# A change to a kernel

A Trainium2 kernel in raw Bass. Each change is traced through the code before it is run; then its result is given, and at the end why.

## The inputs

From the reference program:

~~~python
kernel_name = 'mk_decoder_preln_d1_seqx_r8_495d3c'
~~~

The reference program's inputs, by name, type and shape:

~~~text
x: float32 [4, 256, 256]
ctx_512: float32 [4, 256, 64]
L0_attn_Wqkv: float32 [768, 256]
L0_attn_Wout: float32 [256, 256]
L0_xattn_Wq: float32 [64, 64]
L0_xattn_Wk: float32 [64, 64]
L0_xattn_gamma_raw: float32 []
L0_ffn_gate_w: float32 [256, 64]
L0_ffn_bias: float32 [64]
L0_ffn_w_gate: float32 [64, 256, 96]
L0_ffn_w_up: float32 [64, 256, 96]
L0_ffn_w_down: float32 [64, 96, 256]
L0_ffn_ws_gate: float32 [256, 96]
L0_ffn_ws_up: float32 [256, 96]
L0_ffn_ws_down: float32 [96, 256]
~~~

## The kernel

This version passes the check below. Parts that the changes do not touch are left out, as marked.

~~~python
from contextlib import ExitStack
import numpy as np
import concourse.bass as bass
from concourse import mybir
F32 = mybir.dt.float32
BF16 = mybir.dt.bfloat16
I32 = mybir.dt.int32
ALU = mybir.AluOpType
ACT = mybir.ActivationFunctionType
AX = mybir.AxisListType.X
P = 128
B, S, E = 4, 256, 256
T = B * S
NT = T // P
TPB = S // P
H, D = 16, 16
# ... lines 17 to 19 left out
NE, KE, FF = 64, 6, 96
NG, KG = 8, 4
CAP = 2 * (2 * 128 * KE // NE)
CP = 64
SCALE = 2.5
NP = NE // 2
EPG = 8
PPG = EPG // 2
NSM = NE // EPG
# ... lines 29 to 41 stand in the diff
NEG = -1e30
TERMS_Q = (0, 0, 0, 1, 1, 2)
TERMS_K = (0, 1, 2, 0, 1, 0)
KT = len(TERMS_Q) * D
HPC = P // D
# ... lines 47 to 55 left out
S_UNITS = [("S", 0, 0), ("S", 0, 1), ("S", 1, 0), ("S", 1, 1), ("S", 1, 2), ("S", 1, 3)]
T_UNITS = [("T", 1, 0), ("T", 0, 0), ("T", 0, 1), ("T", 1, 1), ("T", 0, 2), ("T", 0, 3)]
# ... lines 58 to 61 left out
NORMS = []
# ... lines 63 to 77 left out
AREAS["gen"] += [("pos", NG2 - 1)]
AREAS["proj"] += [("sd", 1)]
# ... lines 80 to 86 stand in the diff
        def sb(name, shape, dt=F32):
            return ctx.enter_context(nc.sbuf_tensor(name, shape, dt))
        def pb(name, shape):
            return ctx.enter_context(nc.psum_tensor(name, shape, F32))
        def sem(name):
            return ctx.enter_context(nc.semaphore(name))
        res = sb("res", [P, NT, E])
        rows = sb("rows", [P, NT, ROW])
        x3 = rows[:, :, 0:E]
        meta = rows[:, :, E:ROW].rearrange("p t (e v) -> p t e v", v=2)
        x3T = sb("x3T", [P, 2, T])
        adj = sb("adj", [P, NT, S])
        ring = sb("ring", [P, RA, 2, 2, 2, FF])
        ring_dn = sb("ring_dn", [P, RA, 2, E])
        identf = sb("identf", [P, P])
        identb = sb("identb", [P, P], BF16)
        tri = sb("tri", [P, P], BF16)
        ones = sb("ones", [P, P], BF16)
# ... lines 105 to 110 left out
        keep = sb("keep", [P, 4, NE])
        mv = sb("mv", [P, 3, TPB, 2])
        st6 = sb("st6", [P, TPB, 6])
        rstd = sb("rstd", [P, 3, TPB])
        srs = sb("srs", [P, TPB])
        gam = sb("gam", [P, 4])
# ... lines 117 to 123 stand in the diff
            n = int(np.prod(shape))
            words = n if dt != BF16 else (n + 1) // 2
            a = arena[:, at[phase]:at[phase] + words]
            at[phase] += words
            if dt != F32:
                a = a.bitcast(dt)
            names = "abcde"[:len(shape)]
            if len(shape) > 1:
                a = a.rearrange(f"p ({' '.join(names)}) -> p {' '.join(names)}",
                                **{k: v for k, v in zip(names[1:], shape[1:])})
            return a
        AT = "attention"
        wqkv = cut(AT, 2, 3 * E)
        cosb = cut(AT, S)
        sinb = cut(AT, S)
        xn = cut(AT, 2, TPB, E)
# ... lines 140 to 151 stand in the diff
        kst = [cut(AT, H, S, dt=BF16), kst1, late[:, 1]]
        vaug = cut(AT, 3, TPB, H, 32)
# ... lines 154 to 157 left out
        prob = cut(AT, 6, 1024)
        oT = cut(AT, 4, S)
        otok = cut(AT, TPB, E)
        onT = cut(AT, 2, S)
        rec = cut(AT, TPB, H)
        mix = otok
# ... lines 164 to 168 left out
        MO = "moe"
# ... lines 170 to 184 left out
        selb = cut(MO, 2 * NT - 1, NE, dt=BF16)
        wsel = cut(MO, NT, NE)
        wsum = cut(MO, NT)
        kept = cut(MO, NT, NE)
        goal = cut(MO, NT, NE)
# ... lines 190 to 210 stand in the diff
        fin = cut(MO, NZ, E)
        unit = pb("unit", [P, 2, 1024])
        proj = pb("proj", [P, 1024])
        gen = pb("gen", [P, 512])
        outp = pb("outp", [P, 512])
# ... lines 216 to 222 stand in the diff
        z_zeroed = sem("z_zeroed")
        ring_in = [sem(f"ring_in{i}") for i in range(RP)]
        slots_in = [sem(f"slots_in{i}") for i in range(NX)]
# ... lines 226 to 229 left out
        full = {a: sem(f"{a}_full") for a in AREAS}
        free = {"gen": sem("gen_free"), "proj": sem("proj_free"), "out": sem("out_free"),
                "unit": [sem("unit_free0"), sem("unit_free1")]}
# ... lines 233 to 244 stand in the diff
        index_ready = sem("index_ready")
        xt_full, xt_free, gu_full, act_ready, hid_ready, ht_full, ht_free, y_full, y_free = (
            sem(n) for n in ("xt_full", "xt_free", "gu_full", "act_ready", "hid_ready", "ht_full", "ht_free",
                             "y_full", "y_free"))
        fin_ready = sem("fin_ready")
        def filled(eng, area, name):
            eng.wait_ge(full[area], nth(area, name) + 1)
        def emptied(eng, area, name):
            n = nth(area, name)
            if area == "unit":
                eng.wait_ge(free["unit"][n % 2], n // 2 + 1)
            else:
                eng.wait_ge(free[area], n + 1)
        def unit_free(name):
            return free["unit"][nth("unit", name) % 2]
        def unit_at(name):
# ... lines 261 to 270 stand in the diff
        @block.sync
        def _(sp):
# ... lines 273 to 284 left out
            sp.dma_start(wsgu[:, :, :], ws_gu.rearrange("(c p) n -> p c n", p=P)).then_inc(moe_in, 16)
            sp.dma_start(wsdn[:, :], ws_dn).then_inc(moe_in, 16)
            sp.dma_start(biasb[:, :], bias.to_broadcast((P, NE))).then_inc(moe_in, 16)
# ... lines 288 to 320 stand in the diff
                        zv = z_dram.rearrange("(t p k) n -> t p k n", p=P, k=8)
                        for t in range(NT):
# ... lines 323 to 328 stand in the diff
                    ring_fill(p)
            def slots(g):
                if g >= NX:
                    sp.wait_ge(xt_full, PPG * (g - NX + 1))
                    sp.wait_ge(index_ready, g - NX + 1)
# ... lines 334 to 340 stand in the diff
                slots(g)
            for p in range(RP, NP):
                sp.wait_ge(y_full, p - RP + 1)
                ring_fill(p)
                if p % PPG == 0 and p // PPG < NSM:
                    slots(p // PPG)
            for s in range(NY):
                sp.wait_ge(scattered[s], 16 * (NP // NY))
            zv = z_dram.rearrange("(t p k) n -> t p k n", p=P, k=8)
            ov = out.rearrange("(t p) e -> t p e", p=P)
            def rows_in(i):
                t, cols = PIECES[i]
# ... lines 353 to 363 left out
        def _(pe):
# ... lines 365 to 420 left out
            def t_unit(b, key):
                _, kt, u = key
                claim("unit", (key, b))
                w = S - kt * P
                for j in range(1024 // w):
# ... lines 426 to 437 stand in the diff
                for j in range(4):
                    mm(outp[32 * j:32 * j + 32, c0:c0 + S], vaug[:, b % 3, 0, 4 * hg + j, :],
# ... lines 440 to 455 left out
            def units(n):
                def step(b):
# ... lines 458 to 464 stand in the diff
                        s_unit(b, S_UNITS[n])
                    if b >= 1 and n >= 3:
                        pv(b - 1, n - 3)
                return step
            def last_outputs(b):
# ... lines 470 to 531 left out
            def positions(n):
# ... lines 533 to 538 left out
                for j in range(t1):
                    last = mm(gen[:, t0 * NE:t1 * NE], ones[:, :] if j else tri[:, :], sf[:, (NT - 1 - j + t0) * NE:(NT - 1 - j + t1) * NE], start=(j == 0), stop=(j == t1 - 1))
# ... lines 541 to 559 stand in the diff
                    pe.wait_ge(hid_ready, p - 1)
# ... lines 561 to 565 left out
            def hidden(p):
# ... lines 567 to 569 left out
                nc.tensor.transpose(outp[0:FF, 0:P], hid[:, p % 2, :], identf[:, :]).then_inc(ht_full, 1)
            def down(p):
                pe.wait_ge(ht_free, p + 1)
# ... lines 573 to 580 stand in the diff
                   "D1a": adjacency_turned, "D1b": heads_by_token, "D1d": heads_by_dim, "D1e": project_out,
                   "D3a": transpose_x3, "D3b": router, "Sa": shared_in, "Sc": shared_out, "P": positions, **{f"U{n}": units(n) for n in range(6)}}
# ... lines 583 to 606 left out
        def _(sc):
            steps = [0]
            act_fn = nc.scalar.activation
            def link(ins):
                steps[0] += 1
                ins.then_inc(act_step, 1)
                sc.wait_ge(act_step, steps[0])
# ... lines 614 to 616 left out
            def similarity():
                sc.wait_ge(gamma_in, 16)
                act_fn(gam[:, 1:2], gam[:, 0:1], ACT.Sigmoid).then_inc(gamma_sig, 1)
                for u in range(2):
                    filled(sc, "unit", ("sim", u))
# ... lines 622 to 646 stand in the diff
                    filled(sc, "proj", ("otok", b - 1))
                nc.scalar.copy(oT[:, 2 * half:2 * half + 2, :].rearrange("p g s -> p (g s)"), outp[:, :]).then_inc(free["out"], 1)
            def exponentials(n):
                def step(m):
                    if m == 0:
                        return
                    b = m - 1
                    key = T_UNITS[n]
                    filled(sc, "unit", (key, b))
                    if b == 0 and n == 0:
                        filled(sc, "unit", ("sim", 1))
                    if b >= 1 and n == 0:
                        filled(sc, "out", (1, b - 1))
                    act_fn(prob[:, n, :], unit_at((key, b)), ACT.Exp, scale=D ** -0.5).then_inc(unit_free((key, b)), 1)
                    if n == 5:
                        head_outputs(b, 0)
                return step
            def last_outputs(m):
                if m >= 1:
                    head_outputs(m - 1, 1)
            def output_dims(b):
# ... lines 668 to 673 stand in the diff
                filled(sc, "gen", ("lg", b))
                nc.scalar.copy(logit[:, TPB * b:TPB * b + TPB, :], gen[:, 0:TPB * NE].rearrange("p (t e) -> p t e", t=TPB)).then_inc(free["gen"], 1)
            def scores(n):
# ... lines 677 to 681 left out
                act_fn(score[:, tiles, :], logit[:, tiles, :], ACT.Sigmoid).then_inc(score_ready, 1)
            def shared_silu(n):
# ... lines 684 to 696 stand in the diff
                    sc.wait_ge(gu_full, q + 1)
                    if q >= 2:
                        sc.wait_ge(hid_ready, q - 1)
# ... lines 700 to 708 left out
        def _(gp):
            steps = [0]
            def link(ins):
                steps[0] += 1
                ins.then_inc(pool_step, 1)
                gp.wait_ge(pool_step, steps[0])
            pool = nc.gpsimd
            link(pool.memset(cexp[:, 0:1], -0.5))
            link(pool.memset(identf[:, :], 0.0))
            pool.affine_select(out=identf[:, :], in_=identf[:, :], compare_op=ALU.not_equal, fill=1.0,
# ... lines 719 to 739 stand in the diff
                    end = pool.affine_select(out=sel, in_=sel, compare_op=ALU.not_equal, fill=1.0, base=-16 * j,
                                             pattern=[[-1, H], [0, P]], channel_multiplier=1)
                    if j < 2:
                        link(end)
                end.then_inc(const_ready, 1)
# ... lines 745 to 755 stand in the diff
                link(pool.memset(tri[:, :], 1.0))
                link(pool.affine_select(out=tri[:, :], in_=tri[:, :], compare_op=ALU.is_ge, fill=0.0, base=-1,
                                        pattern=[[1, P]], channel_multiplier=-1))
                link(pool.memset(ones[:, :], 1.0))
# ... lines 760 to 767 stand in the diff
                    return
                gp.wait_ge(shuffled, b)
                pool.tensor_tensor(qks, qks, sinb.unsqueeze(1).broadcast_to((P, 4, S)), ALU.mult).then_inc(sin_done, 1)
            def rope_sum(b):
                if b >= 1:
                    gp.wait_ge(sin_done, b + 1)
                    emptied(gp, "proj", ("qk", b))
                    pool.tensor_tensor(qkc, qkc, qks, ALU.add).then_inc(roped, 1)
# ... lines 776 to 809 stand in the diff
                link(pool.memset(epick, 3 * NEG))
                link(pool.memset(cand[:, :, NE:], 3 * NEG))
                pool.memset(selb[:, 0:NT - 1, :], 0.0).then_inc(pick_ready, 1)
            placements = [(t, k) for t in range(NT) for k in range(KE)]
            def place_rows(n):
                if n and len(placements) == NT * KE:
                    gp.wait_ge(blank_out, 16)
                for _ in range(min(n, len(placements))):
                    t, k = placements.pop(0)
                    gp.wait_ge(place_ready, [t0 <= t < t1 for t0, t1 in GROUPS].index(True) + 1)
# ... lines 820 to 840 stand in the diff
                pool.indirect_dma_start(out=z_dram, out_offset=bass.IndirectOffsetOnAxis(ap=rowi[:, p:p + 1], axis=0),
# ... lines 842 to 847 left out
        def _(ve):
            steps = [0]
            v = nc.vector
            def mark(ins):
                steps[0] += 1
                ins.then_inc(dve_step, 1)
                return steps[0]
            def need(n):
                ve.wait_ge(dve_step, n)
            def link(ins):
                need(mark(ins))
            def adjacency():
                rounds = (TOPA - 1) // 8
                col = (TOPA - 1) % 8
                for t in range(0, NT, 2):
                    ve.wait_ge(sim_ready, t // 4 + 1)
                    last = [0, 0]
                    for r in range(rounds + 1):
# ... lines 866 to 870 left out
                        for i in range(2):
                            if r < rounds:
# ... lines 873 to 879 stand in the diff
                        if i == 0:
                            end = mark(ins)
                    ins.then_inc(adj_row, 1)
# ... lines 883 to 889 left out
            def fill(n):
                for _ in range(n):
                    at_tile[0] = max(at_tile[0], next(filler))
            def stats(kind, b, src):
                k = int(kind[2]) - 1
# ... lines 895 to 932 stand in the diff
                if b >= 1:
                    ve.wait_ge(part2, b)
                pv = proj[:, :].rearrange("p (m s) -> p m s", m=4)
                ins = v.stream_shuffle(qks.rearrange("p m s -> p (m s)"), proj[:, :], [i ^ HPC for i in range(32)])
# ... lines 937 to 940 left out
                v.tensor_tensor(qkc, pv, cosb.unsqueeze(1).broadcast_to((P, 4, S)), ALU.mult).then_inc(free["proj"], 1)
# ... lines 942 to 944 left out
            def rope_sum(b):
# ... lines 946 to 949 left out
                v.tensor_tensor(qkc, qkc, qks, ALU.add).then_inc(roped, 1)
# ... lines 951 to 961 stand in the diff
                    if b >= 2:
                        filled(ve, "unit", (T_UNITS[-1], b - 2))
                    v.tensor_copy(nmT, genb[:, 0:S]).then_inc(free["gen"], 1)
            def maxima(i):
                def step(b):
                    if b == B:
                        return
                    key = S_UNITS[i]
                    _, t, u = key
                    n = P * (t + 1)
                    c = 1024 // n
                    filled(ve, "unit", (key, b))
                    v.tensor_reduce(nmax[:, t, c * u:c * u + c], unit_at((key, b)).rearrange("p (h k) -> p h k", k=n), axis=AX,
                                    op=ALU.max, negate=True).then_inc(unit_free((key, b)), 1)
                return step
# ... lines 977 to 989 left out
                v.tensor_tensor(adj_of(b), adj_of(b), gen[:, :].rearrange("p (t e) -> p t e", t=TPB), ALU.add).then_inc(free["gen"], 1)
# ... lines 991 to 998 left out
            def attention_residual(b):
                filled(ve, "gen", ("att", b))
                v.tensor_tensor(rows_of(b), rows_of(b), gen[:, :].rearrange("p (t e) -> p t e", t=TPB), ALU.add).then_inc(free["gen"], 1)
# ... lines 1002 to 1021 stand in the diff
                done = mark(v.tensor_tensor(sbias[:, ts], score[:, ts], biasb[:, :].unsqueeze(1).broadcast_to((P, nt, NE)), ALU.add))
# ... lines 1023 to 1103 left out
                v.tensor_tensor_scan(fl(rank[:, ts]), fl(keep[:, 0:nt, :]), fl(kept[:, ts]), 0.0, ALU.mult, ALU.add).then_inc(free["gen"], 1)
# ... lines 1105 to 1130 left out
                v.tensor_tensor(r, r, of, ALU.add).then_inc(free["proj"] if n else unit_free(("sd", 0)), 1)
            def slot_meta(g):
                ve.wait_ge(slots_in[g % NX], 32 * (g // NX + 1))
                if g == 0:
                    ve.wait_ge(moe_pads, 1)
# ... lines 1136 to 1149 stand in the diff
                if stage == "G":
                    route_some(b)
# ... lines 1152 to 1160 left out
            for p in range(NP + 3):
                if p < NP:
# ... lines 1163 to 1169 stand in the diff
                    if q >= 2:
                        ve.wait_ge(ht_full, q - 1)
                    v.tensor_tensor(hid[:, q % 2, :], act[:, q % 2, :], unit[:, 1, (q % 2) * 512 + FF:(q % 2) * 512 + 2 * FF], ALU.mult).then_inc(hid_ready, 1)
# ... lines 1173 to 1180 left out
            shared_add(1)
            for i, (t, cols) in enumerate(PIECES):
# ... lines 1183 to 1190 stand in the diff
    ang = np.concatenate([ang, ang], axis=-1).T
    sign = np.where(np.arange(D) % 2 == 0, -1.0, 1.0).astype(np.float32)[:, None]
    cos, sin = np.cos(ang).astype(np.float32), (np.sin(ang) * sign).astype(np.float32)
    return np.repeat(cos, HPC, axis=0), np.repeat(sin, HPC, axis=0)
# ... lines 1195 to 1204 left out
    ins = {
        "x": a(x).reshape(T, E),
        "cosT": cos, "sinT": sin,
        "ctxT": a(ctx_512).reshape(T, DC).T,
        "wxT": _np.stack([a(L0_xattn_Wq).T, a(L0_xattn_Wk).T]),
        "wqkvT": _np.concatenate([w.reshape(HPC, 2, D, E).transpose(1, 2, 0, 3).reshape(E, E) for w in wqk] + [a(L0_attn_Wqkv)[2 * E:]]).T,
# ... lines 1211 to 1229 left out
~~~

## The check

Each version is built for the chip and then run in the instruction-level simulator with its race detector on. The run must end, and the outputs must be finite and agree with the reference within bounds. A version can fail by a data race, a semaphore race, a deadlock, NaN or inf, wrong values, a read of memory that it has not written, or a refusal by the build. The simulator fills memory that was never written with NaN and refuses most reads of bytes that still belong to an earlier tile.

## Change 1, to the kernel above

~~~diff
--- before.py
+++ after.py
@@ -29,13 +29,13 @@
 GROUPS = ((0, 4), (4, 6), (6, 8))
 NG2 = len(GROUPS)
 RA = 8
-RP = 16
+RP = 22
 ROW = 3 * E // 2
 SLOTS = NE * CAP
 FAR = 16384
 NX = 4
 NY = 8
-NZ = 4
+NZ = 8
 PIECES = [(t, slice(0, E)) for t in range(NT - 1)] + [(NT - 1, slice(0, E // 2)), (NT - 1, slice(E // 2, E))]
 WARM = 14
 EPS = 1e-5
@@ -80,7 +80,6 @@
 def nth(area, name):
     return AREAS[area].index(name)
 def decoder_kernel(nc, x, cosT, sinT, ctxT, wxT, wqkvT, woT, gamma, gate_w, bias, w_gu, w_dn, ws_gu, ws_dn, out):
-    qk_dram = nc.dram_tensor("qk_parts", [B, 2, 3, P, TPB * S], BF16, kind="Internal").ap()
     slot_dram = nc.dram_tensor("slot_rows", [SLOTS, ROW], F32, kind="Internal").ap()
     z_dram = nc.dram_tensor("expert_rows", [T * 8, E], F32, kind="Internal").ap()
     with ExitStack() as ctx:
@@ -117,7 +116,10 @@
         blank = sb("blank", [P, ROW])
         zero = blank[:, 0:E]
         cexp = sb("cexp", [P, 2])
-        ARENA = 31680
+        shift = sb("shift", [P, 3, TPB])
+        grow = sb("grow", [P, TPB])
+        nmean = sb("nmean", [P, TPB])
+        ARENA = 31744
         arena = sb("arena", [P, ARENA])
         at = {"attention": 0, "moe": 0}
         def cut(phase, *shape, dt=F32):
@@ -140,12 +142,13 @@
         xnT = cut(AT, 2, 2, S)
         qkc = cut(AT, 4, S)
         qks = cut(AT, 4, S)
-        parts = cut(AT, 3, 4, S, dt=BF16)
+        parts = [cut(AT, 3, 4, S, dt=BF16),
+                 ring_dn[:, RA - 6:].rearrange("p r e n -> p (r e n)")[:, 0:6 * S].bitcast(BF16).rearrange("p (j a s) -> p j a s", j=3, a=4)]
         qst1, kst1 = cut(AT, H, S, dt=BF16), cut(AT, H, S, dt=BF16)
         simS = cut(AT, NT, S)
         work = cut(AT, 2, S)
         wo = cut(AT, 2, E)
-        masks = cut(AT, P, dt=BF16)
+        masks, masksT = cut(AT, P, dt=BF16), cut(AT, P, dt=BF16)
         sel = cut(AT, H, P, dt=BF16)
         late = ring[:, RA - 6:].rearrange("p r e c g f -> p (r e c g f)")[:, 0:H * S].bitcast(BF16).rearrange("p (a h s) -> p a h s", a=2, h=H)
         qst = [cut(AT, H, S, dt=BF16), qst1, late[:, 0]]
@@ -190,21 +193,20 @@
         rank = cut(MO, NT, NE)
         top8 = cut(MO, NT, 8)
         place = cut(MO, NT, 8, dt=I32)
-        assert at["moe"] <= 7680
+        assert at[MO] <= 7680
+        xg = arena[:, 0:NX * PPG * ROW].rearrange("p (x q w) -> p x q w", x=NX, q=PPG)
+        at[MO] = NX * PPG * ROW + PPG * (ROW + 4)
+        base = at[MO]
+        ring2 = cut(MO, RP - RA, 2 * 2 * 2 * FF + 2 * E)
         hsh = cut(MO, T)
         ssh = cut(MO, T)
         rowi = cut(MO, NP, dt=I32)
         wslot = cut(MO, NP)
-        xg = cut(MO, NX, PPG, ROW)
-        xg_flat = arena[:, at[MO] - NX * PPG * ROW:at[MO] + PPG * (ROW + 4)]
         xgT = cut(MO, 2, 2, P)
         act = cut(MO, 2, FF)
         hid = cut(MO, 2, FF)
         hidT = cut(MO, 2, P)
         yrow = cut(MO, NY, E)
-        base = at[MO]
-        ring2 = cut(MO, RP - RA, 2, 2, 2 * FF)
-        ring2_dn = cut(MO, RP - RA, 2, E)
         assert at[MO] <= ARENA
         at[MO] = base
         zin = cut(MO, NZ, KE, E)
@@ -216,7 +218,6 @@
         genb = gen[:, :].bitcast(BF16)
         x_in = [sem(f"x_in{b}") for b in range(B)]
         ctx_in, gamma_in, rope_in, wqkv_in, wo_in, moe_in = (sem(n) for n in ("ctx_in", "gamma_in", "rope_in", "wqkv_in", "wo_in", "moe_in"))
-        parts_out = [[sem(f"parts_out{b}_{j}") for j in range(3)] for b in range(B)]
         stack_in = [sem(f"stack_in{b}") for b in range(B)]
         blank_out = sem("blank_out")
         placed = [sem(f"placed{k}") for k in range(KE)]
@@ -233,12 +234,11 @@
         ident_ready, pads_ready, const_ready, order_ready, pick_ready, moe_pads = (
             sem(n) for n in ("ident_ready", "pads_ready", "const_ready", "order_ready", "pick_ready", "moe_pads"))
         zero_ready = sem("zero_ready")
-        gamma_sig = sem("gamma_sig")
-        var_ready, rstd_ready = sem("var_ready"), sem("rstd_ready")
+        gamma_sig, gamma_ready, vaug_ready = sem("gamma_sig"), sem("gamma_ready"), sem("vaug_ready")
+        var_ready, norm_ready, spread_ready = sem("var_ready"), sem("norm_ready"), sem("spread_ready")
         xn_ready, shuffled, sin_done, roped, part0, rest_ready, part1, part2 = (
             sem(n) for n in ("xn_ready", "shuffled", "sin_done", "roped", "part0", "rest_ready", "part1", "part2"))
-        shift_ready, prob_ready, sim_ready, adj_half, adj_row = (
-            sem(n) for n in ("shift_ready", "prob_ready", "sim_ready", "adj_half", "adj_row"))
+        shift_ready, sim_ready, adj_row = (sem(n) for n in ("shift_ready", "sim_ready", "adj_row"))
         x3_ready = sem("x3_ready")
         score_ready, sel_ready, place_ready = sem("score_ready"), sem("sel_ready"), sem("place_ready")
         sh_act = sem("sh_act")
@@ -261,10 +261,12 @@
             return unit[:, nth("unit", name) % 2, :]
         def gate_up_weights(p):
             s = p % RP
-            return ring[:, s].rearrange("p e c g f -> p e c (g f)") if s < RA else ring2[:, s - RA]
+            if s < RA:
+                return ring[:, s].rearrange("p e c g f -> p e c (g f)")
+            return ring2[:, s - RA, 0:8 * FF].rearrange("p (e c n) -> p e c n", e=2, c=2)
         def down_weights(p):
             s = p % RP
-            return ring_dn[:, s] if s < RA else ring2_dn[:, s - RA]
+            return ring_dn[:, s] if s < RA else ring2[:, s - RA, 8 * FF:].rearrange("p (e n) -> p e n", e=2)
         def probs_at(key):
             return prob[:, T_UNITS.index(key), :]
         block = ctx.enter_context(nc.Block())
@@ -288,33 +290,21 @@
             def ring_fill(p):
                 sp.dma_start(gate_up_weights(p).rearrange("p e c n -> p (e c n)"), w_gu[p]).then_inc(ring_in[p % RP], 16)
                 sp.dma_start(down_weights(p)[0:FF].rearrange("p e n -> p (e n)"), w_dn[p]).then_inc(ring_in[p % RP], 16)
-            def store(b, j):
+            def stack(b, j):
                 sp.wait_ge((part0, part1, part2)[j], b + 1)
-                sp.dma_start(qk_dram[b, :, j].rearrange("a p n -> p a n"), parts[:, j].rearrange("p (a c) s -> p a (c s)", a=2)).then_inc(parts_out[b][j], 16)
-            def load(b, newest):
-                sp.wait_ge(parts_out[b][newest], 16)
                 for a, dst, terms in ((0, qst, TERMS_Q), (1, kst, TERMS_K)):
-                    for n, m in ((0, 3), (3, 2), (5, 1)):
-                        if max(terms[n:n + m]) != newest:
-                            continue
-                        to = dst[b % 3][n * D:(n + m) * D].rearrange("p h s -> p (h s)")
-                        src = qk_dram[b, a].rearrange("j (d h) n -> (j d) (h n)", d=D)
-                        if m > 1 and terms[n] == terms[n + 1]:
-                            src = src[terms[n] * D:(terms[n] + 1) * D].unsqueeze(0).broadcast_to((m, D, H * S))
-                        else:
-                            src = src[terms[n] * D:(terms[n] + m) * D]
-                        sp.dma_start(to, src).then_inc(stack_in[b], 16)
-            later = {("A2d", 1): range(0, 1), ("A2d", 2): range(1, RA - 6), ("D3a", 1): range(RA - 6, RA), ("D3a", 3): range(RA, RP)}
+                    src = parts[b % 2][:, j, 2 * a:2 * a + 2, :].rearrange("p c s -> p (c s)")
+                    for n, term in enumerate(terms):
+                        if term == j:
+                            to = dst[b % 3][n * D:(n + 1) * D].rearrange("p (g c) s -> p g (c s)", c=2)
+                            sp.dma_start(to, src).then_inc(stack_in[b], 16)
+            later = {("A2d", 1): range(0, 1), ("A2d", 2): range(1, RA - 6), ("D3a", 1): range(RA - 6, RA + 5), ("D3a", 3): range(RA + 5, RP)}
             for stage, b in STEPS:
                 if stage == "A2d":
                     if b >= 3:
                         filled(sp, "unit", (T_UNITS[-1], b - 3))
-                    store(b, 0)
-                    store(b, 1)
-                    load(b, 0)
-                    store(b, 2)
-                    load(b, 1)
-                    load(b, 2)
+                    for j in range(3):
+                        stack(b, j)
                     if b == B - 1:
                         sp.wait_ge(zero_ready, 1)
                         sp.dma_start(slot_dram.rearrange("(a p) w -> p a w", p=P), blank[:, :].unsqueeze(1).broadcast_to((P, SLOTS // P, ROW))).then_inc(blank_out, 16)
@@ -323,6 +313,7 @@
                             sp.dma_start(zv[t, :, 0:KE, :], zero[:, :].unsqueeze(1).broadcast_to((P, KE, E))).then_inc(z_zeroed, 16)
                 if (stage, b) == ("D3a", 1):
                     filled(sp, "unit", (T_UNITS[-1], 2))
+                    sp.wait_ge(adj_row, B)
                 if (stage, b) == ("D3a", B - 1):
                     filled(sp, "gen", ("att", B - 1))
                 for p in later.get((stage, b), ()):
@@ -334,7 +325,6 @@
                 for e in range(2):
                     src = slot_dram[g * EPG * CAP:(g + 1) * EPG * CAP].rearrange("(q e s) w -> e s q w", e=2, s=CAP)[e]
                     sp.dma_start(xg[CP * e:CP * e + CAP, g % NX], src).then_inc(slots_in[g % NX], 16)
-            sp.wait_ge(moe_pads, 1)
             for k in range(KE):
                 sp.wait_ge(placed[k], 16 * NT)
             for g in range(NX):
@@ -426,12 +416,13 @@
                     h = 1024 // w * u + j
                     area = unit_at((key, b))[:, j * w:(j + 1) * w]
                     mm(area, kst[b % 3][0:KT, h, kt * P:(kt + 1) * P], qst[b % 3][0:KT, h, kt * P:S], start=True, stop=False)
+                    mm(area[:, 0:P], identb[:, :], masksT, start=False, stop=False)
                     last = mm(area, sel[:, h, :], nmT[:, kt * P:S], start=False, stop=True)
                 last.then_inc(full["unit"], 1)
             def pv(b, hg):
                 key0, key1 = ("T", 0, hg), ("T", 1, hg // 2)
-                order = T_UNITS
-                pe.wait_ge(prob_ready, 6 * b + max(order.index(key0), order.index(key1)) + 1)
+                emptied(pe, "unit", (key0, b))
+                emptied(pe, "unit", (key1, b))
                 if hg % 2 == 0:
                     claim("out", (hg // 2, b))
                 c0 = (hg % 2) * S
@@ -458,7 +449,7 @@
                     if n == 0 and b >= 1:
                         emptied(pe, "gen", ("mT", b - 1))
                     if n == 0 and b < B:
-                        pe.wait_ge(stack_in[b], 16 * 6)
+                        pe.wait_ge(stack_in[b], 16 * 2 * len(TERMS_Q))
                     if b >= 1:
                         t_unit(b - 1, T_UNITS[n])
                     if b < B:
@@ -541,19 +532,22 @@
                 last.then_inc(full["gen"], 1)
             def keep_clock(n):
                 for _ in range(n):
-                    mm(proj[:, 0:448], ones[:, :], selb.rearrange("p t e -> p (t e)")[:, 0:448], start=True, stop=True)
+                    mm(proj[:, 0:384], ones[:, :], ones[:, :].unsqueeze(1).broadcast_to((P, 3, P)), start=True, stop=True)
             def tokens_in(p):
                 g, q = divmod(p, PPG)
-                if p == 0:
-                    pe.wait_ge(moe_pads, 1)
                 if q == 0:
                     pe.wait_ge(slots_in[g % NX], 32 * (g // NX + 1))
                 if p >= 2:
                     pe.wait_ge(xt_free, p - 1)
                 for c in range(2):
-                    last = nc.tensor.transpose(unit[:, 0, (p % 2) * 512 + c * P:(p % 2) * 512 + (c + 1) * P], xg[:, g % NX, q, c * P:(c + 1) * P], identf[:, :])
+                    for e in range(2):
+                        at0 = e * 512 + (p % 2) * 2 * CP + c * CP
+                        own = slice(CP * e, CP * e + CAP)
+                        last = nc.tensor.transpose(unit[:, 0, at0:at0 + CAP], xg[own, g % NX, q, c * P:(c + 1) * P], identf[own, own])
                 last.then_inc(xt_full, 1)
             def gate_up(p):
+                if p == 0:
+                    pe.wait_ge(moe_pads, 1)
                 pe.wait_ge(xt_free, p + 1)
                 pe.wait_ge(ring_in[p % RP], 32 * (p // RP + 1))
                 if p >= 2:
@@ -573,8 +567,8 @@
                 if p >= 2:
                     pe.wait_ge(y_free, p - 1)
                 for e in range(2):
-                    last = mm(proj[CP * e:CP * e + CP, (p % 2) * 512:(p % 2) * 512 + E], hidT[:, p % 2, CP * e:CP * (e + 1)],
-                              down_weights(p)[:, e, :], start=True, stop=True, tile_position=(0, CP * e))
+                    last = mm(proj[CP * e:CP * e + CP, (p % 2) * 512:(p % 2) * 512 + E], hidT[0:FF, p % 2, CP * e:CP * (e + 1)],
+                              down_weights(p)[0:FF, e, :], start=True, stop=True, tile_position=(0, CP * e))
                 last.then_inc(y_full, 1)
             run = {"X0": lambda b: context_projection(0), "X1": lambda b: context_projection(1), "X2": lambda b: similarity(),
                    "A1b": transpose_norm, "A1c": project_qk, "A1d": project_v, "MT": shifts_turned, "ME": last_outputs,
@@ -622,25 +616,45 @@
                     nc.scalar.copy(simS[:, 4 * u:4 * u + 4, :].rearrange("p t s -> p (t s)"), unit[:, u, :]).then_inc(sim_ready, 1)
                     act_fn(adj[:, 4 * u:4 * u + 4, :].rearrange("p t s -> p (t s)"), unit[:, u, :], ACT.Sigmoid,
                            scale=1.0 / (HC * (DC // HC) ** 0.5)).then_inc(free["unit"][u], 1)
+            def spread(dst, src, kind, b):
+                k = int(kind[2]) - 1
+                sc.wait_ge(norm_ready, NORMS.index((kind, b)) + 1)
+                for t in range(TPB):
+                    ins = act_fn(dst[:, t, :], src[:, t, :], ACT.Identity, bias=shift[:, k, t:t + 1], scale=rstd[:, k, t:t + 1])
+                return ins
+            def rows_of(b):
+                return res[:, TPB * b:TPB * b + TPB, :]
+            def norm1(b):
+                if b >= 2:
+                    filled(sc, "gen", ("xnT", b - 2))
+                spread(xn[:, b % 2], rows_of(b), "ln1", b).then_inc(xn_ready, 1)
+            def mixing(b):
+                if b == 0:
+                    sc.wait_ge(gamma_ready, 1)
+                sc.wait_ge(norm_ready, NORMS.index(("ln2", b)) + 1)
+                for t in range(TPB):
+                    ins = act_fn(mix[:, t, :], adj[:, TPB * b + t, :], ACT.Identity, bias=shift[:, 1, t:t + 1], scale=gam[:, 3:4])
+                ins.then_inc(spread_ready, 1)
+            def moe_input(b):
+                spread(x3[:, TPB * b:TPB * b + TPB, :], rows_of(b), "ln3", b).then_inc(x3_ready, 1)
             def norm_dims(b):
                 filled(sc, "gen", ("xnT", b))
                 nc.scalar.copy(xnT[:, b % 2].rearrange("p c s -> p (c s)"), gen[:, :]).then_inc(free["gen"], 1)
             def values(b):
                 filled(sc, "gen", ("v", b))
                 if b == 0:
-                    sc.wait_ge(pads_ready, 2)
+                    sc.wait_ge(vaug_ready, 1)
                 if b >= 3:
                     filled(sc, "out", (1, b - 3))
                 nc.scalar.copy(vaug[:, b % 3, :, :, 0:D], gen[:, :].rearrange("p (t h d) -> p t h d", t=TPB, h=H)).then_inc(free["gen"], 1)
             def first_part(b):
                 sc.wait_ge(roped, b + 1)
-                if b >= 1:
-                    for j in range(3):
-                        sc.wait_ge(parts_out[b - 1][j], 16)
-                nc.scalar.copy(parts[:, 0], qkc).then_inc(part0, 1)
+                if b >= 2:
+                    sc.wait_ge(stack_in[b - 2], 16 * 2 * len(TERMS_Q))
+                nc.scalar.copy(parts[b % 2][:, 0], qkc).then_inc(part0, 1)
             def second_part(b):
                 sc.wait_ge(rest_ready, b + 1)
-                nc.scalar.copy(parts[:, 1], qkc).then_inc(part1, 1)
+                nc.scalar.copy(parts[b % 2][:, 1], qkc).then_inc(part1, 1)
             def head_outputs(b, half):
                 filled(sc, "out", (half, b))
                 if b >= 1:
@@ -668,6 +682,7 @@
                 filled(sc, "gen", ("onT", b))
                 nc.scalar.copy(onT.rearrange("p c s -> p (c s)"), gen[:, :]).then_inc(free["gen"], 1)
             def x3_dims(b):
+                moe_input(b)
                 filled(sc, "gen", ("x3T", b))
                 nc.scalar.copy(x3T[:, :, b * S:(b + 1) * S], gen[:, :].rearrange("p (c s) -> p c s", c=2)).then_inc(free["gen"], 1)
             def logits(b):
@@ -684,13 +699,12 @@
                 filled(sc, "unit", ("sg", n))
                 act_fn(ssh[0:FF, n * 512:(n + 1) * 512], unit_at(("sg", n))[0:FF, 0:512], ACT.Silu).then_inc(sh_act, 1)
             run = {"X0": lambda b: copy_ctx("QT", cq), "X1": lambda b: copy_ctx("KT", ck), "X2": lambda b: similarity(),
-                   "A1b": norm_dims, "A1d": values, "A2b": first_part, "A2d": second_part, "ME": last_outputs,
+                   "A1a": norm1, "D2": mixing, "A1b": norm_dims, "A1d": values, "A2b": first_part, "A2d": second_part, "ME": last_outputs,
                    "D1d": output_dims, "D3a": x3_dims, "D3b": logits, "R": scores, "Sa": shared_silu, **{f"U{n}": exponentials(n) for n in range(6)}}
             for stage, b in STEPS:
                 if stage in run:
                     run[stage](b)
             shared_silu(1)
-            sc.wait_ge(moe_pads, 1)
             for p in range(NP + 3):
                 if 0 <= p - 1 < NP:
                     q = p - 1
@@ -719,21 +733,30 @@
                                base=0, pattern=[[-1, P]], channel_multiplier=1).then_inc(ident_ready, 1)
             gp.wait_ge(ident_ready, 1)
             def inverse_root(kind, b):
-                gp.wait_ge(var_ready, NORMS.index((kind, b)) + 1)
-                if NORMS.index((kind, b)):
-                    gp.wait_ge(rstd_ready, NORMS.index((kind, b)))
+                n = NORMS.index((kind, b))
                 k = int(kind[2]) - 1
+                gp.wait_ge(var_ready, n + 1)
+                if b >= 1:
+                    gp.wait_ge({"ln1": xn_ready, "ln2": spread_ready, "ln3": x3_ready}[kind], b)
+                pool.tensor_scalar(nmean[:, :], mv[:, k, :, 0], -1.0, None, ALU.mult)
                 link(pool.tensor_scalar(srs[:, :], mv[:, k, :, 1], EPS, None, ALU.add))
-                end = pool.tensor_tensor(rstd[:, k, :], srs[:, :], cexp[:, 0:1].broadcast_to((P, TPB)), ALU.pow)
+                link(pool.tensor_tensor(rstd[:, k, :], srs[:, :], cexp[:, 0:1].broadcast_to((P, TPB)), ALU.pow))
                 if kind == "ln2":
-                    link(end)
-                    end = pool.tensor_scalar(rstd[:, k, :], rstd[:, k, :], gam[:, 2:3], None, ALU.mult)
-                end.then_inc(rstd_ready, 1)
+                    link(pool.tensor_scalar(rstd[:, k, :], rstd[:, k, :], gam[:, 2:3], None, ALU.mult))
+                    link(pool.tensor_scalar(grow[:, :], rstd[:, k, :], 1.0, None, ALU.add))
+                pool.tensor_tensor(shift[:, k, :], nmean[:, :], rstd[:, k, :], ALU.mult).then_inc(norm_ready, 1)
+                gp.wait_ge(norm_ready, n + 1)
             def constants():
+                link(pool.memset(vaug.rearrange("p a t h d -> p (a t h d)"), 0.0))
+                pool.memset(vaug[:, :, :, :, D:D + 1].rearrange("p a t h o -> p (a t h) o"), 1.0).then_inc(vaug_ready, 1)
+                gp.wait_ge(vaug_ready, 1)
                 link(pool.tensor_copy(identb[:, :], identf[:, :]))
                 link(pool.memset(masks, 0.0))
                 link(pool.affine_select(out=masks, in_=masks, compare_op=ALU.is_ge, fill=NEG, base=0,
                                         pattern=[[-1, P]], channel_multiplier=1))
+                link(pool.memset(masksT, 0.0))
+                link(pool.affine_select(out=masksT, in_=masksT, compare_op=ALU.is_ge, fill=NEG, base=0,
+                                        pattern=[[1, P]], channel_multiplier=-1))
                 link(pool.memset(nmp, 0.0))
                 link(pool.memset(sel, 0.0))
                 for j in range(3):
@@ -745,11 +768,8 @@
             def gamma_constants():
                 gp.wait_ge(gamma_sig, 1)
                 link(pool.tensor_scalar(gam[:, 2:3], gam[:, 1:2], -1.0, 1.0, ALU.mult, ALU.add))
-                link(pool.tensor_scalar(gam[:, 3:4], gam[:, 1:2], 0.5, None, ALU.mult))
-                for u in range(2):
-                    emptied(gp, "unit", ("sim", u))
-                    half = adj[:, 4 * u:4 * u + 4, :].rearrange("p t s -> p (t s)")
-                    pool.tensor_scalar(half, half, gam[:, 3:4], None, ALU.mult).then_inc(adj_half, 1)
+                pool.tensor_scalar(gam[:, 3:4], gam[:, 1:2], 0.5, None, ALU.mult).then_inc(gamma_ready, 1)
+                gp.wait_ge(gamma_ready, 1)
                 link(pool.memset(blank[:, :], 0.0))
                 pool.memset(blank[:, E:ROW].rearrange("p (e v) -> p e v", v=2)[:, :, 1], float(FAR)).then_inc(zero_ready, 1)
             def moe_constants():
@@ -760,8 +780,7 @@
                 link(pool.iota(ebase[:, :], pattern=[[-CAP, NE]], base=FAR, channel_multiplier=0, allow_small_or_imprecise_dtypes=True))
                 link(pool.iota(tok8[:, :], pattern=[[8 * P, NT]], base=-1, channel_multiplier=8, allow_small_or_imprecise_dtypes=True))
                 link(pool.memset(keep[:, :, :], 1.0))
-                link(pool.memset(keep[:, :, 0:1], 0.0))
-                pool.memset(ring_dn[FF:P].rearrange("p a e n -> p (a e n)"), 0.0).then_inc(order_ready, 1)
+                pool.memset(keep[:, :, 0:1], 0.0).then_inc(order_ready, 1)
                 gp.wait_ge(order_ready, 1)
             def times_sin(b):
                 if b == 0:
@@ -776,34 +795,18 @@
             def first_rest(b):
                 if b >= 1:
                     gp.wait_ge(part0, b + 1)
-                    pool.tensor_tensor(qkc, qkc, parts[:, 0], ALU.subtract).then_inc(rest_ready, 1)
+                    pool.tensor_tensor(qkc, qkc, parts[b % 2][:, 0], ALU.subtract).then_inc(rest_ready, 1)
             def third_part(b):
                 if b >= 1:
                     gp.wait_ge(part1, b + 1)
-                    pool.tensor_tensor(parts[:, 2], qkc, parts[:, 1], ALU.subtract).then_inc(part2, 1)
+                    pool.tensor_tensor(parts[b % 2][:, 2], qkc, parts[b % 2][:, 1], ALU.subtract).then_inc(part2, 1)
                 if b == 1:
                     gamma_constants()
                 if b == 2:
                     moe_constants()
-            def norm1(b):
-                inverse_root("ln1", b)
-                if b == 0:
-                    constants()
-            def causal(n):
-                def step(m):
-                    if m == 0:
-                        return
-                    key = T_UNITS[n]
-                    emptied(gp, "unit", (key, m - 1))
-                    w = S - key[1] * P
-                    v = prob[:, n, :].rearrange("p (h q) -> p h q", q=w)[:, :, 0:P]
-                    pool.affine_select(out=v, in_=v, compare_op=ALU.is_ge, fill=0.0, base=0,
-                                       pattern=[[0, 1024 // w], [1, P]], channel_multiplier=-1).then_inc(prob_ready, 1)
-                return step
             def routing_constants(_):
                 filled(gp, "gen", ("v", B - 1))
-                for j in range(3):
-                    gp.wait_ge(parts_out[B - 1][j], 16)
+                gp.wait_ge(stack_in[B - 1], 16 * 2 * len(TERMS_Q))
                 filled(gp, "unit", (T_UNITS[-1], 1))
                 link(pool.memset(gsum, NEG))
                 link(pool.memset(gpick, NEG))
@@ -820,21 +823,19 @@
                     pool.indirect_dma_start(out=slot_dram, out_offset=bass.IndirectOffsetOnAxis(ap=place[:, t, k:k + 1], axis=0),
                                             in_=rows[:, t, :], in_offset=None, bounds_check=SLOTS - 1,
                                             oob_is_err=False).then_inc(placed[k], 16)
-            run = {"V": routing_constants, "Z": place_rows, "A1a": norm1, "A2a": times_sin, "A2b": rope_sum, "A2c": first_rest, "A2d": third_part,
-                   "D1e": lambda b: inverse_root("ln2", b), "D2": lambda b: inverse_root("ln3", b), **{f"U{n}": causal(n) for n in range(6)}}
+            run = {"V": routing_constants, "Z": place_rows, "A1a": lambda b: inverse_root("ln1", b), "A2a": times_sin, "A2b": rope_sum, "A2c": first_rest, "A2d": third_part,
+                   "D1e": lambda b: inverse_root("ln2", b), "D2": lambda b: inverse_root("ln3", b)}
             for stage, b in STEPS:
+                if (stage, b) == ("A1b", 0):
+                    constants()
                 if stage in run:
                     run[stage](b)
             place_rows(NT * KE - TPB * KE - (NT * KE - len(placements)))
             gp.wait_ge(x3_ready, B)
-            emptied(gp, "gen", ("onT", B - 1))
             filled(gp, "gen", ("att", B - 1))
-            link(pool.memset(hidT, 0.0))
+            link(pool.memset(xgT, 0.0))
             link(pool.memset(rowi, FAR))
-            link(pool.memset(wslot, 0.0))
-            link(pool.memset(ring2_dn[FF:P].rearrange("p a e n -> p (a e n)"), 0.0))
-            link(pool.memset(xg[32:64, :, :, 0:E], 0.0))
-            pool.memset(xg[96:128, :, :, 0:E], 0.0).then_inc(moe_pads, 1)
+            pool.memset(wslot, 0.0).then_inc(moe_pads, 1)
             place_rows(TPB * KE)
             def scatter(p):
                 gp.wait_ge(y_free, p + 1)
@@ -873,7 +874,7 @@
                                 need(last[i])
                                 last[i] = mark(v.match_replace(work[:, i, :], best[:, i, :], simS[:, t + i, :] if r == 0 else work[:, i, :], NEG))
                                 yield t
-                    ve.wait_ge(adj_half, t // 4 + 1)
+                    emptied(ve, "unit", ("sim", t // 4))
                     for i in range(2):
                         need(last[i])
                         ins = v.scalar_tensor_tensor(adj[:, t + i, :], simS[:, t + i, :], best[:, i, col:col + 1], adj[:, t + i, :], ALU.is_ge, ALU.mult)
@@ -895,38 +896,25 @@
                 if NORMS.index((kind, b)):
                     ve.wait_ge(var_ready, NORMS.index((kind, b)))
                 ends = [mark(v.bn_stats(st6[:, t, :], src[:, t, :])) for t in range(TPB)]
+                if kind == "ln1" and b:
+                    ve.wait_ge(xn_ready, b)
+                if kind == "ln3" and b:
+                    ve.wait_ge(x3_ready, b)
                 for t in range(TPB):
                     need(ends[t])
                     ins = v.bn_aggr(mv[:, k, t, :], st6[:, t, :])
                 ins.then_inc(var_ready, 1)
-            def normalise(dst, src, kind, b):
-                k = int(kind[2]) - 1
-                ve.wait_ge(rstd_ready, NORMS.index((kind, b)) + 1)
-                for t in range(TPB):
-                    ins = v.tensor_scalar(dst[:, t, :], src[:, t, :], mv[:, k, t, 0:1], rstd[:, k, t:t + 1], ALU.subtract, ALU.mult)
-                return ins
             def pads():
                 v.memset(ctxs[DC:P, :], 0.0)
                 v.memset(wx[DC:P, :, :], 0.0)
                 v.memset(wx[0:DC, :, DC:P], 0.0).then_inc(pads_ready, 1)
-            def value_pads():
-                link(v.memset(vaug.rearrange("p a t h d -> p (a t h d)"), 0.0))
-                v.memset(vaug[:, :, :, :, D:D + 1].rearrange("p a t h o -> p (a t h) o"), 1.0).then_inc(pads_ready, 1)
             def rows_of(b):
                 return res[:, TPB * b:TPB * b + TPB, :]
             def adj_of(b):
                 return adj[:, TPB * b:TPB * b + TPB, :]
             def norm1_stats(b):
                 ve.wait_ge(x_in[b], 16)
-                if b >= 1:
-                    ve.wait_ge(xn_ready, b)
                 stats("ln1", b, rows_of(b))
-            def norm1(b):
-                if b >= 2:
-                    filled(ve, "gen", ("xnT", b - 2))
-                normalise(xn[:, b % 2], rows_of(b), "ln1", b).then_inc(xn_ready, 1)
-                if b == 0:
-                    value_pads()
             def rope_products(b):
                 filled(ve, "proj", ("qk", b))
                 ve.wait_ge(rope_in, 32)
@@ -951,11 +939,11 @@
             def first_rest(b):
                 if b == 0:
                     ve.wait_ge(part0, 1)
-                    v.tensor_tensor(qkc, qkc, parts[:, 0], ALU.subtract).then_inc(rest_ready, 1)
+                    v.tensor_tensor(qkc, qkc, parts[0][:, 0], ALU.subtract).then_inc(rest_ready, 1)
             def third_part(b):
                 if b == 0:
                     ve.wait_ge(part1, 1)
-                    v.tensor_tensor(parts[:, 2], qkc, parts[:, 1], ALU.subtract).then_inc(part2, 1)
+                    v.tensor_tensor(parts[0][:, 2], qkc, parts[0][:, 1], ALU.subtract).then_inc(part2, 1)
             def shifts_turned(b):
                 if b >= 1:
                     filled(ve, "gen", ("mT", b - 1))
@@ -1002,20 +990,20 @@
                 emptied(ve, "gen", ("att", b))
                 stats("ln2", b, rows_of(b))
             def mixing(b):
-                link(normalise(mix, rows_of(b), "ln2", b))
-                link(v.tensor_tensor(mix, mix, adj_of(b), ALU.add))
-                link(v.tensor_tensor(rows_of(b), rows_of(b), mix, ALU.add))
+                ve.wait_ge(norm_ready, NORMS.index(("ln2", b)) + 1)
+                ve.wait_ge(spread_ready, b + 1)
+                for t in range(TPB):
+                    r = res[:, TPB * b + t, :]
+                    end = mark(v.scalar_tensor_tensor(r, r, grow[:, t:t + 1], mix[:, t, :], ALU.mult, ALU.add))
+                need(end)
                 stats("ln3", b, rows_of(b))
-            def moe_input(b):
-                normalise(x3[:, TPB * b:TPB * b + TPB, :], rows_of(b), "ln3", b).then_inc(x3_ready, 1)
             def routing(n):
                 t0, t1 = GROUPS[n]
                 nt = t1 - t0
                 ts = slice(t0, t1)
                 gs = slice(t0 * NG, t1 * NG)
                 if n == 0:
-                    for j in range(3):
-                        ve.wait_ge(parts_out[B - 1][j], 16)
+                    ve.wait_ge(stack_in[B - 1], 16 * 2 * len(TERMS_Q))
                     filled(ve, "gen", ("v", B - 1))
                     ve.wait_ge(pick_ready, 1)
                 ve.wait_ge(score_ready, n + 1)
@@ -1136,14 +1124,14 @@
                 cols = slice(PPG * g, PPG * (g + 1))
                 for e in range(2):
                     first = (g % NX) * PPG * ROW + E + 2 * (EPG * g + e)
-                    some = xg_flat[CP * e:CP * e + CAP, first:first + PPG * (ROW + 4)].rearrange("p (q w) -> p q w", q=PPG)
+                    some = arena[CP * e:CP * e + CAP, first:first + PPG * (ROW + 4)].rearrange("p (q w) -> p q w", q=PPG)
                     v.tensor_copy(wslot[CP * e:CP * e + CAP, cols], some[:, :, 0])
                     ins = v.tensor_copy(rowi[CP * e:CP * e + CAP, cols], some[:, :, 1])
                 ins.then_inc(index_ready, 1)
             pads()
-            run = {"A1a": norm1_stats, "A1b": norm1, "A2a": rope_products, "A2b": rope_sum, "A2c": first_rest, "A2d": third_part,
+            run = {"A1a": norm1_stats, "A2a": rope_products, "A2b": rope_sum, "A2c": first_rest, "A2d": third_part,
                    "MT": shifts_turned, "MS": shift_parts, "D1a": add_transposed, "D1c": head_average, "D1e": attention_residual,
-                   "D2": mixing, "D3a": moe_input, "R": route_next, "Sb": shared_hidden, "Sd": shared_add, **{f"U{n}": maxima(n) for n in range(6)}}
+                   "D2": mixing, "R": route_next, "Sb": shared_hidden, "Sd": shared_add, **{f"U{n}": maxima(n) for n in range(6)}}
             for stage, b in STEPS:
                 if stage == "F":
                     fill(b)
@@ -1163,7 +1151,10 @@
                     ve.wait_ge(xt_full, p + 1)
                     if p >= 2:
                         ve.wait_ge(gu_full, p - 1)
-                    v.tensor_copy(xgT[:, p % 2], unit[:, 0, (p % 2) * 512:(p % 2) * 512 + E].rearrange("p (c s) -> p c s", c=2)).then_inc(xt_free, 1)
+                    if p == 0:
+                        ve.wait_ge(moe_pads, 1)
+                    v.tensor_copy(xgT[:, p % 2].rearrange("p c (e s) -> p e c s", e=2)[:, :, :, 0:CAP],
+                                  unit[:, 0, :].rearrange("p (e j c s) -> p e j c s", e=2, j=4, c=2)[:, :, p % 2, :, 0:CAP]).then_inc(xt_free, 1)
                 if 0 <= p - 1 < NP:
                     q = p - 1
                     ve.wait_ge(act_ready, q + 1)
@@ -1183,8 +1174,13 @@
                 ve.wait_ge(z_in[i % NZ], 16 * (i // NZ + 1))
                 if i >= NZ:
                     ve.wait_ge(out_done[i % NZ], 16 * (i // NZ))
-                link(v.reduce_sum(fin[:, i % NZ, cols], zin[:, i % NZ, :, cols].rearrange("p k e -> p e k"), axis=AX))
-                v.tensor_tensor(fin[:, i % NZ, cols], fin[:, i % NZ, cols], res[:, t, cols], ALU.add).then_inc(fin_ready, 1)
+                z = zin[:, i % NZ]
+                half = mark(v.tensor_tensor(z[:, 0:3, cols], z[:, 0:3, cols], z[:, 3:6, cols], ALU.add))
+                need(half)
+                pair = mark(v.tensor_tensor(z[:, 0, cols], z[:, 0, cols], z[:, 1, cols], ALU.add))
+                rest = mark(v.tensor_tensor(z[:, 2, cols], z[:, 2, cols], res[:, t, cols], ALU.add))
+                need(rest)
+                v.tensor_tensor(fin[:, i % NZ, cols], z[:, 0, cols], z[:, 2, cols], ALU.add).then_inc(fin_ready, 1)
 def rope_tables():
     inv = 1.0 / np.float32(10000.0) ** (np.arange(0, D, 2, dtype=np.float32) / np.float32(D))
     ang = np.outer(np.arange(S, dtype=np.float32), inv.astype(np.float32)).astype(np.float32)
~~~

### Trace

1. Hunks in order.
 - Constants: `RP` 16 to 22, `NZ` 4 to 8.
 - `qk_dram` and `parts_out` go; stacks are copied SBUF to SBUF.
 - New `shift`, `grow`, `nmean`; `ARENA` +64 words; `parts` becomes two buffers, the second in `ring_dn`; `masksT` is added.
 - MoE layout: `xg` at arena 0, `ring2` at `base`, then `hsh`, `ssh`, `rowi` and the rest.
 - Semaphores: `gamma_ready`, `vaug_ready`, `norm_ready`, `spread_ready` in; `rstd_ready`, `prob_ready`, `adj_half` out.
 - SP: `stack`, a new `later`, an `adj_row` wait, `moe_pads` wait dropped.
 - PE: mask by matmul, `pv` waits, `keep_clock`, `tokens_in` banks, `down` on FF rows.
 - ACT: `spread`, `norm1`, `mixing`, `moe_input`.
 - Pool: `inverse_root`, `constants`, pads; `causal` removed.
 - DVE: norms moved off, `mixing`, the `xgT` copy, the final sum.

2. Arena. One `ring2` slot is 8*96 + 512 = 1280 words and there are 14, so 17920. `base` = 4*4*384 + 4*388 = 7696. `ring2` ends at 25616, `hsh` 26640, `ssh` 27664, `rowi` and `wslot` 27728, `xgT` 28240, `act` and `hid` 28624, `hidT` 28880, `yrow` 30928, under 31744. `zin` and `fin` end at 7696 + 12288 + 2048 = 22032. Both fit. The full SBUF sum cannot be formed because lines 105-110 are left out; growth is about 300 bytes.

3. Does `parts[1]` in `ring_dn` slots 2 to 4 get overwritten while the stack DMAs still read it? Its last user is b = 3. The fill at ("D3a", 1) follows `filled(sp, "unit", (T_UNITS[-1], 2))`. PE reaches that unit in step b = 3, after `pe.wait_ge(stack_in[b], 16 * 2 * len(TERMS_Q))`, which is 192 = 12 DMAs of 16. The copies have landed; closed.

4. `ring2` slots 0 to 4 fill 7696 to 14096 at that same stage. In the attention layout this is `qst1` and `kst1` (7680 to 11776), `simS` (to 13824) and part of `work` (to 14336). The first two belong to b = 1, whose units all precede `(T_UNITS[-1], 2)` on PE. The other two are closed by `sp.wait_ge(adj_row, B)`: the adjacency loop runs t = 0, 2, 4, 6, giving 4 increments.

5. `masksT` keeps zero where q - k >= 0 and puts NEG elsewhere. The area has keys on partitions and queries on columns, so `identb` times `masksT` added to `area[:, 0:P]` is the causal mask before Exp. `pv` waits on the `free["unit"]` increment of the Exp that wrote `prob`. This closes.

6. Norm chain. `shift` = -mean * rstd, with `Identity(scale * x + bias)`. For ln2, `grow` = 1 + rstd*(1 - g), and `mix` = 0.5 g adj + shift, so res*grow + mix is the old sum. Reuse of `rstd` and `shift` waits on `xn_ready`, `spread_ready` or `x3_ready` at b. `gam[:, 3:4]` is covered by `gamma_ready`. `mv` for ln2 is read by Pool before `norm_ready`, which DVE's `mixing` has awaited. This closes on the printed lines.

7. Padding rows. CAP = 2*(1536//64) = 48. `xgT` is zeroed and only columns 0:CAP of each half are copied, so `hid` rows 48 to 63 are zero. `down` reads only `0:FF` of `hidT` and the weights, so the dropped zeroing of rows FF to P is not missed. `moe_pads` now gates DVE at p = 0 and `gate_up(0)`. Closed.

8. `xg` over arena 0 to 6144 covers most of the routing tiles. `slots` comes after `sp.wait_ge(placed[k], 16 * NT)` for each k, so all indirect DMAs have finished, and with them the routing steps they waited for through `place_ready`. `keep_clock` no longer reads `selb`. Closed.

9. `tokens_in` banks: `at0 = e * 512 + (p % 2) * 2 * CP + c * CP`. The two row tiles (start partitions 0 and 64) go to separate banks, as the Trainium skill's PSUM page requires. But both parities of p now sit in both banks, where before parity chose the bank. `tokens_in(p)` waits only for `xt_free >= p - 1`, so transposes of p may write while DVE copies p - 1 from the same bank. The PSUM page calls that a collision even at disjoint columns. Whether `gate_up(p - 1)`, which waits `xt_free >= p`, runs first on PE is decided in the left-out PE loop. It stays possible, not shown.

10. `hsh` and `ssh` moved from low arena to 25616 to 27664, inside `prob`. Whether stage "Sa" for n = 0 precedes the last `pv` depends on `STEPS`, which is left out. Open.

11. Now the SP tail with `RP` = 22. NP = 32, PPG = 4, NSM = 8, NX = 4. First `for g in range(NX):` issues `slots(0)` to `slots(3)`. Then `for p in range(RP, NP):` issues slots only through `if p % PPG == 0 and p // PPG < NSM: slots(p // PPG)`.
 With the old RP = 16 the trips p = 16, 20, 24, 28 issued g = 4, 5, 6, 7. With RP = 22 the loop starts at p = 22: trips 22 and 23 issue nothing, 24 issues g = 6, 28 issues g = 7. Groups 4 and 5 are never issued. Is there another printed caller? None is seen; the old pairing RP = NX * PPG = 16 made the loop complete, and the diff leaves this loop untouched.

12. Consequence. PE `tokens_in(16)`: g = 4, q = 0, so `pe.wait_ge(slots_in[g % NX], 32 * (g // NX + 1))` asks `slots_in[0] >= 64`. Only group 0 increments `slots_in[0]`, by 2*16 = 32. `slots_in[1]` likewise stops at 32. DVE `slot_meta(4)` asks for the same 64. SP itself passes: trip 24 needs `xt_full >= 12` and `index_ready >= 3`, trip 28 needs 16 and 4, and the largest `y_full` wanted is 10, all reachable with p up to 15. SP then waits for `scattered[s] >= 16 * 4`, which needs all 32 scatters. PE stands at p = 16 for ever, so the scatters stop and SP never leaves.

13. Final sum: `z[:, 0:3] + z[:, 3:6]`, then pairs and the residual, with `need` between dependent steps. It is six terms plus `res`, correct, though never reached.

14. Ranking. The missing `slots(4)` and `slots(5)` stop the run on every schedule. The shared transpose bank of step 9 could be met earlier, at p = 1, but depends on left-out PE order; `hsh` over `prob` likewise. The forecast is a hang, with a PSUM bank conflict as the chief alternative.

Verdict before the run: it deadlocks (chance of passing: 3 in 100).

### Result

The version failed with a data race.

~~~text
PsumBankConflict: PSUM bank conflict (core 0): DVE READ(unit) and the earlier PE WRITE(unit) both use PSUM bank 0, partitions 0-31, and nothing orders them: the earlier instruction is PE instruction #1015 and engine DVE is only synchronized with PE instructions through #1012.
Prior Instruction I-1514 :  PE Matmult out=[dt.float32@unit_set+192:[[2048, 128], [1, 48]]] in=[dt.float32@identf_set:[[128, 48], [1, 48]], dt.float32@arena_set+512:[[31744, 48], [1, 128]]] start_tensor_calc=True stop_tensor_calc=True is_transpose=True tile_size=(64, 128) tile_position=(0, 0) 
Current Instruction I-3914 : DVE TensorCopy wait:S[moe_pads]>=1 out=[dt.float32@arena_set+27728:[[31744, 128], [64, 2], [128, 2], [1, 48]]] in=[dt.float32@unit_set:[[2048, 128], [512, 2], [64, 2], [1, 48]]]  update:S[xt_free]++1
~~~

## Trying a fix

Step 9 holds: Matmult I-1514, output unit+192, is `tokens_in(1)` (e = 0, c = 1), PE #1015. DVE's I-3914 copies token tile 0 from bank 0, synchronized only through #1012. Its wait must cover p - 1. Steps 11 and 12, masked here, also need `slots(4)` and `slots(5)` issued.

~~~diff
--- before.py
+++ after.py
@@ -330,9 +330,10 @@
             for g in range(NX):
                 slots(g)
-            for p in range(RP, NP):
+            for p in range(RP, RP + PPG * (NSM - NX)):
                 sp.wait_ge(y_full, p - RP + 1)
-                ring_fill(p)
-                if p % PPG == 0 and p // PPG < NSM:
-                    slots(p // PPG)
+                if p < NP:
+                    ring_fill(p)
+                if (p - RP) % PPG == 0:
+                    slots(NX + (p - RP) // PPG)
             for s in range(NY):
                 sp.wait_ge(scattered[s], 16 * (NP // NY))
@@ -538,6 +539,6 @@
                 if q == 0:
                     pe.wait_ge(slots_in[g % NX], 32 * (g // NX + 1))
-                if p >= 2:
-                    pe.wait_ge(xt_free, p - 1)
+                if p >= 1:
+                    pe.wait_ge(xt_free, p)
                 for c in range(2):
                     for e in range(2):
~~~

Transposes of p now follow the copy of p - 1, so both banks are idle; row tiles keep separate banks. SP trips 22, 26, 30 and 34 issue groups 4 to 7, and the largest `y_full` wanted is 16, reachable with groups 0 to 4. The stricter wait should not close a cycle, but the PE loop is left out. Untested tail code, such as the final sum over eight `zin` buffers, is the remaining risk; passing is likelier than not. Chance of passing: 75 in 100.

The patched version passed the check.

The run confirms both hunks together; neither was tested alone, and the patched version was not run on a chip. The wait that the fix changed is PE's, in `tokens_in`, and not one of DVE's I-3914; it cures the conflict by giving up an overlap: transposes of p no longer run beside the copy of p - 1. Letting `p % 2` choose the bank in `tokens_in` and in the `xgT` copy, under the old guard, should keep it, if the two row tiles were then kept from writing one bank together. In the SP loop, trips 32, 33 and 35 to 37 only wait.

## Why change 1 failed

The rule is the message's, and the PSUM page states it too: two engines on one bank and quadrant must be ordered, even at disjoint columns. The guard `if p >= 2: pe.wait_ge(xt_free, p - 1)` leaves one copy outstanding, which suits two buffers in separate banks. The original kernel had them: `(p % 2) * 512`.

On a chip the overlap would do harm: the PSUM page gives `PSUM_COLLISION`, status 1004 and wrong reads.

The second fault, read from the code, has its own rule: a loop that issues work at fixed trip numbers has to start no later than the first of them. With `RP` equal to `NX * PPG` it did.

The trace in hindsight. Step 9 found the pair, then left it "possible, not shown" because the PE loop is left out; step 14 wrongly ranked the hang above it. The printed guard does not settle the PE order. `gate_up(p)` waits `xt_free` at p + 1, so if `gate_up(p - 1)` always preceded `tokens_in(p)`, the wait `xt_free, p - 1` would be redundant. In a prefetch one pair ahead `gate_up(p - 2)` precedes `tokens_in(p)` and waits `xt_free` at p - 1, so the guard would be redundant there too; it is the message that shows the prefetch.

Steps 11 and 12 hold by the code (not run): groups 4 and 5 are never issued, so PE would stop at p = 16, long after p = 1. The patched version lacks that fault.

Step 10's "inside `prob`" was asserted without a sum, but the printed cuts bear it out: they reach word 23168 before `prob`, and the 8224 words from `prob` to `rec` must end by 31744, so `prob` starts between 23168 and 23520 and covers 25616 to 27664. The passing run reported no fault there.

To carry over. When a change re-places a double-buffered PSUM area, check whether the two buffers still lie in different banks or different quadrants. Where they do not, each write and the other buffer's read must be ordered, one way or the other. Read how far ahead the writer's wait lets it run, starting with the first trips that have no wait.
